# A change to a kernel

A Trainium2 kernel in raw Bass. Each change is traced through the code before it is run; then its result is given, and at the end why.

## The inputs

From the reference program:

~~~python
kernel_name = 'mk_adaln_ffn_d1_seqx_r4_637a3e'
_drawn_inputs = setup_inputs
def setup_inputs(seed: int=0):
    np.random.seed(seed)
    _w = jnp.asarray
    def _rec_inputs():
        import jax
        import jax.numpy as jnp
        _rk = jax.random.key(seed)
        x = -0.000125 + 0.9999 * jax.random.normal(jax.random.fold_in(_rk, 1), (32, 64, 256), jnp.float32)
        _lenS = 64 - jax.random.randint(jax.random.fold_in(_rk, 7), (32,), 0, max(1, 64 // 4) + 1, jnp.int32)
        _lenS2 = 64 - jax.random.randint(jax.random.fold_in(_rk, 8), (32,), 0, max(1, 64 // 4) + 1, jnp.int32)
        cond_1024 = jax.random.uniform(jax.random.fold_in(_rk, 11), (32, 256), jnp.float32, 0.0, 0.999927)
        return (x, cond_1024)
    x, cond_1024 = _rec_inputs()
    def _L0_cond_setup():
        import jax, jax.numpy as jnp
        import numpy as np
        DT = 0.001
        key = jax.random.key(seed)
        k1, k2 = jax.random.split(key)
        inputs = jax.random.normal(k1, (16, 512, 256), dtype=jnp.float32)
        initial_state = jax.random.uniform(k2, (16, 256), dtype=jnp.float32)
        return {'inputs': inputs, 'initial_state': initial_state}
    _L0_cond_all = _L0_cond_setup()
    _L0_cond_in = {k: v for k, v in _L0_cond_all.items() if k in ()}
    del _L0_cond_all
    def _L0_ffn_setup():
        import jax, jax.numpy as jnp
        import numpy as np
        HID, FFN, E, K = (256, 1024, 8, 2)
        CAP_FACTOR = 1.25
        key = jax.random.key(seed)
        k1, k2, k3, k4 = jax.random.split(key, 4)
        B, T = (4, 512)
        x = jax.random.normal(k1, (B, T, HID), dtype=jnp.float32)
        router_w = jax.random.normal(k2, (E, HID), dtype=jnp.float32) * 0.02
        w1 = jax.random.normal(k3, (E, HID, FFN), dtype=jnp.float32) * 0.02
        w2 = jax.random.normal(k4, (E, FFN, HID), dtype=jnp.float32) * 0.02
        return {'x': x, 'router_w': router_w, 'w1': w1, 'w2': w2}
    _L0_ffn_all = _L0_ffn_setup()
    _L0_ffn_in = {k: v for k, v in _L0_ffn_all.items() if k in ('router_w', 'w1', 'w2')}
    del _L0_ffn_all
    return {'x': x, 'cond_1024': cond_1024, 'L0_ffn_router_w': _L0_ffn_in['router_w'], 'L0_ffn_w1': _L0_ffn_in['w1'], 'L0_ffn_w2': _L0_ffn_in['w2']}
def setup_inputs(seed=0):
    import zlib
    import numpy as np
    out = dict(_drawn_inputs(seed))
    spreads = {}
    factors = {}
    for name, (base, spread) in spreads.items():
        noise = np.random.default_rng([zlib.crc32(name.encode()), seed]).standard_normal(out[name].shape)
        drawn = base * np.exp(spread * noise) if base else spread * noise
        out[name] = jnp.asarray(drawn.astype(out[name].dtype))
    for name, factor in factors.items():
        out[name] = (out[name] * factor).astype(out[name].dtype)
    return out
~~~

## The kernel

This version passes the check below. Parts that the changes do not touch are left out, as marked.

~~~python
from contextlib import ExitStack
import concourse.bass as bass
import numpy as np
from concourse import mybir
F32 = mybir.dt.float32
F32R = mybir.dt.float32r
BF16 = mybir.dt.bfloat16
I32 = mybir.dt.int32
U32 = mybir.dt.uint32
ALU = mybir.AluOpType
ACT = mybir.ActivationFunctionType
AX_X = mybir.AxisListType.X
P = 128
DT = np.float32(0.001)
SPIKE = float(np.float32(1.0) / DT)
TOP_K = 2
CAP_FACTOR = 1.25
HALF_ULP = 2.0 ** -25
RUN_MAX = 0.49
FAR = 4096.0
def adaln_ffn_kernel(nc, x, cond, router_w, w1, w2, out):
    B, T, H = x.shape
    E, _, FFN = w1.shape
    N = B * T
    TILES = N // P
    BPT = P // T
    KC = H // P
    FC = FFN // P
    CAP = max(1, int(CAP_FACTOR * N / E * TOP_K))
    ST = 2
    SLOTS = ST * P
    PAIRS = P
    EVENTS = P
    JM = 8
    D = E // 2
    INFO = PAIRS + JM + 2
    X_MAX = RUN_MAX / (T * float(DT)) - 0.05
    PARTS = ((0, 10), (10, TILES))
    WARM_START = 8
    WARM = (3, 3, 1)
    POOL_TILES = 1
    XG = TILES // 2
    GW = 2 * H
# ... lines 44 to 47 left out
    with ExitStack() as ctx:
        def sb(name, shape, dt=F32):
            return ctx.enter_context(nc.sbuf_tensor(name, shape, dt))
        def psum(name, shape, dt=F32):
            return ctx.enter_context(nc.psum_tensor(name, shape, dt))
        def sem(name):
            return ctx.enter_context(nc.semaphore(name))
# ... lines 55 to 84 left out
        RING = 4
        rate = sb("rate", [P, RING, 2, H])
        theta_tok = sb("theta_tok", [P, TILES, H])
        XW = H + 4
# ... lines 89 to 93 left out
        before = sb("before", [P, TILES + 1])
# ... lines 95 to 98 left out
        slot_info = sb("slot_info", [P, ST, 3])
        chan = sb("chan", [P, ST, JM])
        chan_hit = sb("chan_hit", [P, ST, JM])
        hits = sb("hits", [P, ST])
# ... lines 103 to 116 left out
        places = sb("places", [P, ST, 2 * E])
# ... lines 118 to 126 left out
        PI = 4
# ... lines 128 to 140 left out
        WR = 4
# ... lines 142 to 159 left out
        NV = 1 + 1 + ST + 1 + 2 * ST * E
# ... lines 161 to 186 left out
        GQ = 4
        NQ = TILES // GQ
        V = 28
# ... lines 190 to 203 left out
        small_in = sem("small_in")
        x_in = [sem(f"x_in{i}") for i in range(XG)]
        w2_in = [sem(f"w2_in{i}") for i in range(E)]
        copied = sem("copied")
        vec = sem("vec")
        theta_set = sem("theta_set")
        thetas = sem("thetas")
# ... lines 211 to 285 left out
        CUM = [bank[i] for i in range(3)]
        DIF = [bank[3 + i] for i in range(3)]
        TH = [bank[6 + i] for i in range(2)]
# ... lines 289 to 291 left out
        info_ps = bank[6][:, 32:32 + ST * 3].rearrange("p (t i) -> p t i", t=ST)
        keyed_ps = [bank[2 + t][:, 0:H] for t in range(ST)]
        logit_s = bank[4][:, 0:ST * E].rearrange("p (t e) -> p t e", t=ST)
        rank_ps_s = bank[5][:, 0:ST * 2 * E].rearrange("p (t e) -> p t e", t=ST)
# ... lines 296 to 298 left out
        MAP = [bank[i][:, 0:INFO] for i in (0, 1, 6, 7)]
        OUT = [bank[t][:, 0:H] for t in range(ST)]
        HID = [[bank[2], bank[3]], [bank[4], bank[5]]]
        Y = [bank[6][:, 0:H], bank[7][:, 0:H]]
        CH = FC // 2
# ... lines 304 to 311 left out
        def _(sp):
            sp.dma_start(cond3[:, :], cond.unsqueeze(0).to_broadcast([3, B, H])).then_inc(small_in, 16)
            for g in range(XG):
                sp.dma_start(x_sb[:, 2 * g:2 * g + 2, :], x_tiles[:, 2 * g:2 * g + 2, :]).then_inc(x_in[g], 16)
            for e in range(E):
# ... lines 317 to 319 left out
                if e == 1:
                    for g in range(XG):
                        sp.wait_ge(x_in[g], 16)
                    sp.dma_start(out_tiles, x_sb[:, :, :]).then_inc(copied, 16)
# ... lines 324 to 367 left out
            def numbers(out, pattern, base=0, step=0):
                return g.iota(out, pattern, base=base, channel_multiplier=step,
                              allow_small_or_imprecise_dtypes=True)
# ... lines 371 to 375 left out
            g.memset(x_bound[:, :], -X_MAX).then_inc(masks, 1)
            g.memset(before[:, 0:1], 0.0).then_inc(masks, 1)
            numbers(place[:, :], [[1, EVENTS]]).then_inc(masks, 1)
            numbers(eight[:, :], [[1, JM]]).then_inc(masks, 1)
            numbers(part[:, :], [[0, 1]], step=1).then_inc(masks, 1)
            numbers(slot_no[:, :], [[P, ST]], step=1).then_inc(masks, 1)
            numbers(desc[:, :], [[-1, E]], E).then_inc(masks, 1)
            g.memset(first_two[:, :], 0.0).then_inc(consts, 1)
            g.memset(faults[:, 1:2], 0.0).then_inc(masks, 1)
            for e in range(E):
                g.memset(slot_map[:, :, e, INFO - 1:INFO], float(e % 2 * H) - FAR).then_inc(masks, 1)
            pool.wait_ge(consts, 10)
            g.memset(first_two[:, 0:1], 1.0).then_inc(masks, 1)
            g.memset(first_two[:, E + 1:E + 2], 1.0).then_inc(masks, 1)
            pool.wait_ge(slot1_set, 1)
            for k in range(KC):
                g.affine_select(out=key_diag[:, k, :], in_=slot1[:, k * P:(k + 1) * P], compare_op=ALU.is_equal,
                                fill=0.0, base=0, pattern=[[-1, P]], channel_multiplier=1).then_inc(masks, 1)
            for d in range(D):
                g.memset(w1_got[:, d, :], 0.0).then_inc(cleared, 1)
            pool.wait_ge(cleared, D)
            pool.wait_ge(slots_set, 2)
            for j in range(TILES - POOL_TILES, TILES):
                g.tensor_scalar(to_slot[:, j, :], slot1[:, :], slot_of[:, j:j + 1], None, ALU.is_equal).then_inc(slotted2, 1)
            def split_w2(e):
                pool.wait_ge(w2_hi_set, e + 1)
                if e >= 2:
                    pool.wait_ge(y_ready, e - 1)
                g.tensor_tensor(w2_lo[:, e % 2, :, :], w2_sb[:, e % WR, :, :], w2_hi[:, e % 3, :, :],
                                ALU.subtract).then_inc(w2_lo_set[e], 1)
            def map_pairs(e):
                for t in range(ST):
                    ins = g.tensor_scalar(slot_map[:, t, e, 0:PAIRS], slot1[:, 0:PAIRS], pair_at[:, t, e:e + 1],
                                          None, ALU.is_equal)
                ins.then_inc(pairs_mapped, 1)
            def gather(d):
                pool.wait_ge(indexed, d + 1)
                g.indirect_dma_start(
                    out=w1_got[:, d, :], out_offset=None, in_=w1_rows[:, :],
                    in_offset=bass.IndirectOffsetOnAxis(ap=w1_index[:, d:d + 1], axis=0),
                    bounds_check=E * H - 1, oob_is_err=False, compute_op=ALU.bypass).then_inc(w1_in[d], 16)
            split_w2(0)
            pool.wait_ge(pair_at_set, 1)
            for e in range(1, 4):
                map_pairs(e)
            gather(0)
            map_pairs(4)
            map_pairs(5)
            gather(1)
            map_pairs(6)
            map_pairs(7)
            gather(2)
            gather(3)
            split_w2(3)
            split_w2(5)
            pool.wait_ge(copied, 16)
            for t in range(ST):
                pool.wait_ge(out_set, t + 1)
                g.indirect_dma_start(
                    out=out_rows[:, :], out_offset=bass.IndirectOffsetOnAxis(ap=out_index[:, t:t + 1], axis=0),
                    in_=ffn_out[:, t, :], in_offset=None, bounds_check=N - 1, oob_is_err=False,
                    compute_op=ALU.add).then_inc(added, 16)
            pool.wait_ge(added, 16 * ST)
        MASKS = 30
        @block.tensor
        def _(pe):
            def keep_warm(n):
                for _ in range(n):
                    nc.tensor.matmul(bank[2][:, 0:4 * P], ones_b[:, :],
                                     ones_b[:, :].unsqueeze(1).to_broadcast([P, 4, P]), start=True, stop=True)
            def spread_theta(g):
                if g >= 2:
                    pe.wait_ge(theta_out, g - 1)
                for i in range(2):
                    j = 2 * g + i
                    mm = nc.tensor.matmul(TH[g % 2][:, i * H:(i + 1) * H],
                                          spread[:, BPT * j:BPT * (j + 1), :].rearrange("k b t -> k (b t)"),
                                          theta3[:, :], start=True, stop=True)
                mm.then_inc(thetas, 1)
            def cumulate(g):
                pe.wait_ge(rates, g + 1)
                if g >= 3:
                    pe.wait_ge(floored, g - 2)
                nc.tensor.matmul(CUM[g % 3][:, 0:GW], cum_seq[:, :],
                                 rate[:, g % RING, :, :].rearrange("p j c -> p (j c)"),
                                 start=True, stop=True).then_inc(cums, 1)
            def difference(g):
                pe.wait_ge(floored, g + 1)
                if g == 2:
                    pe.wait_ge(router_out, 1)
                if g >= 3:
                    pe.wait_ge(counted, 2 * (g - 2))
                nc.tensor.matmul(DIF[g % 3][:, 0:GW], step_seq[:, :],
                                 floors[:, g % RING, :, :].rearrange("p j c -> p (j c)"),
                                 start=True, stop=True).then_inc(diffs, 1)
            def count_active(part):
                lo, hi = PARTS[part]
                pe.wait_ge(act_set, part + 1)
                pe.wait_ge(masks, MASKS)
                if part == 0:
                    pe.wait_ge(theta_out, XG)
                nc.tensor.matmul(within_ps[:, lo:hi], cum_tile[:, :], active[:, lo:hi], start=True, stop=True)
                nc.tensor.matmul(total_ps_s[:, lo:hi], ones_b[:, :], active[:, lo:hi], start=True, stop=True).then_inc(prefixed, 1)
            pe.wait_ge(ones_set, 1)
            keep_warm(WARM_START)
            pe.wait_ge(few_in, 16)
            pe.wait_ge(masks, 6)
            for k in range(KC):
                mm = nc.tensor.transpose(bank[5][:, k * E:(k + 1) * E], router_rows[:, k * P:(k + 1) * P], ident[0:E, 0:E])
            mm.then_inc(router_t, 1)
            keep_warm(4)
            pe.wait_ge(theta_set, 1)
            spread_theta(0)
            spread_theta(1)
            for g in range(XG):
                cumulate(g)
                if g + 2 < XG:
                    spread_theta(g + 2)
                if g:
                    difference(g - 1)
            count_active(0)
            difference(XG - 1)
            def compact_tile(j):
                if j < TILES - POOL_TILES:
                    pe.wait_ge(slotted, j + 1)
                else:
                    pe.wait_ge(slotted2, j + 1 - (TILES - POOL_TILES))
                for k in range(KC):
                    mm = nc.tensor.matmul(slotsT_ps[k], spikes[:, j, k * P:(k + 1) * P], to_slot[:, j, :],
                                          start=(j == 0), stop=(j == TILES - 1))
                return mm
            for j in range(4):
                compact_tile(j)
            count_active(1)
            for j in range(4, TILES):
                mm = compact_tile(j)
            mm.then_inc(compactT, 1)
            pe.wait_ge(router3_set, 1)
            pe.wait_ge(info_set, len(PARTS))
            def take_info(t):
                for j in range(TILES):
                    mm = nc.tensor.matmul(info_ps[:, t, :], to_slot[:, j, t * P:(t + 1) * P], spikes[:, j, H:H + 3],
                                          start=(j == 0), stop=(j == TILES - 1))
                mm.then_inc(informed, 1)
            take_info(0)
            pe.wait_ge(spikesT_out, 1)
            pe.wait_ge(spikesT_out2, 1)
            for t in range(ST):
                for i, k in ((i, k) for i in range(3) for k in range(KC)):
                    mm = nc.tensor.matmul(logit_s[:, t, :], spikesT[:, k, t * P:(t + 1) * P], router3[:, i, k, :],
                                          start=(i == 0 and k == 0), stop=(i == 2 and k == KC - 1))
            mm.then_inc(logits, 1)
            take_info(1)
            for t in range(ST):
                for k in range(KC):
                    mm = nc.tensor.matmul(keyed_ps[t][:, k * P:(k + 1) * P], spikesT[:, k, t * P:(t + 1) * P],
                                          key_diag[:, k, :], start=True, stop=True)
            mm.then_inc(keyed_mm, 1)
            def count_slots(dst, src):
                for t in range(ST):
                    mm = nc.tensor.matmul(dst[:, t, :], cum_tile[:, :], src[:, t, :], start=True, stop=(t == 0))
                    for before_t in range(t):
                        mm = nc.tensor.matmul(dst[:, t, :], ones_b[:, :], src[:, before_t, :],
                                              start=False, stop=(before_t == t - 1))
                return mm
            pe.wait_ge(chose, TOP_K)
            count_slots(rank_ps_s, chosen).then_inc(ranked, 1)
            nc.tensor.matmul(place_ps[:, 0, :], ones_b[:, :], zeros_b[:, :], start=True, stop=False)
            pe.wait_ge(routes, 1)
            for t in range(ST):
                if t:
                    nc.tensor.matmul(place_ps[:, t, :], ones_b[:, :], routed[:, 0, :], start=True, stop=False)
                for u in range(ST):
                    nc.tensor.matmul(place_ps[:, t, 1::2], ones_b[:, :], routed[:, u, 0::2],
                                     start=False, stop=False, skip_group_check=True)
                mm = nc.tensor.matmul(place_ps[:, t, :], cum_tile[:, :], routed[:, t, :], start=False, stop=True)
            mm.then_inc(placed, 1)
            def make_map(d):
                n = 0
                for e in (2 * d, 2 * d + 1):
                    pe.wait_ge(maps_set, e + 1)
                    if e:
                        pe.wait_ge(pairs_mapped, e)
                    for edge in (from_start, from_end):
                        for t in range(ST):
                            mm = nc.tensor.matmul(MAP[d], edge[:, t, e, :], slot_map[:, t, e, :],
                                                  start=(n == 0), stop=(n == 4 * ST - 1))
                            n += 1
                mm.then_inc(mapped, 1)
            def take_pairs():
                pe.wait_ge(info_set2, 1)
                for e in range(E):
                    for t in range(ST):
                        mm = nc.tensor.matmul(pair_ps[:, e, :], slot_map[:, t, e, 0:PAIRS], pair_info[:, t, :, e],
                                              start=(t == 0), stop=(t == ST - 1))
                mm.then_inc(pair_mm, 1)
            def hidden(d):
                pe.wait_ge(w1_in[d], 16)
                pe.wait_ge(map_out, d + 1)
                for half in range(2):
                    if d >= 2:
                        pe.wait_ge(h_done, 4 * (d - 2) + 2 + half + 1)
                    for i in range(CH):
                        f = half * CH + i
                        mm = nc.tensor.matmul(HID[d % 2][half][:, i * PAIRS:(i + 1) * PAIRS],
                                              w1_got[:, d, f * P:(f + 1) * P], ev_pair[:, d, :], start=True, stop=True)
                    mm.then_inc(h_ready, 1)
            def project(e):
                d = e // 2
                if e >= 2:
                    pe.wait_ge(y_set, e - 1)
                    if e % 2:
                        pe.wait_ge(y_hi_set, d)
                else:
                    pe.wait_ge(map_out, 3 + e)
                pe.wait_ge(w2_hi_set, e + 1)
                for f in range(FC):
                    if f % CH == 0:
                        pe.wait_ge(h_done, 4 * d + f // CH + 1)
                    nc.tensor.matmul(Y[e % 2], hT_hi[:, d % 2, f, :], w2_hi[:, e % 3, f, :],
                                     start=(f == 0), stop=False)
                pe.wait_ge(w2_lo_set[e], 1)
                for f in range(FC):
                    nc.tensor.matmul(Y[e % 2], hT_hi[:, d % 2, f, :], w2_lo[:, e % 2, f, :],
                                     start=False, stop=False)
                for f in range(FC):
                    if f % CH == 0:
                        pe.wait_ge(h_lo_set, 2 * d + f // CH + 1)
                    mm = nc.tensor.matmul(Y[e % 2], hT_lo[:, d % 2, f, :], w2_hi[:, e % 3, f, :],
                                          start=False, stop=(f == FC - 1))
                mm.then_inc(y_ready, 1)
            def combine(d):
                pe.wait_ge(paired, d + 1)
                if d == D - 1:
                    pe.wait_ge(y_set, 2 * d + 2)
                    for t in range(ST):
# ... lines 612 to 682 left out
        def _(act):
            act.dma_start(router_rows[:, :], router_w).then_inc(few_in, 16)
            def take_theta(g):
                act.wait_ge(thetas, g + 1)
                nc.scalar.copy(theta_tok[:, 2 * g:2 * g + 2, :].rearrange("p j c -> p (j c)"), TH[g % 2][:, 0:GW]).then_inc(theta_out, 1)
            def take_spikes(g):
                act.wait_ge(diffs, g + 1)
                for i in range(2):
                    j = 2 * g + i
                    nc.scalar.activation(spikes[:, j, 0:H], DIF[g % 3][:, i * H:(i + 1) * H], ACT.Copy,
                                         accum_out=count[:, j:j + 1]).then_inc(counted, 1)
            for g in range(XG):
                take_theta(g)
                if g >= 3:
                    take_spikes(g - 3)
            for g in range(XG - 3, XG):
                take_spikes(g)
            act.wait_ge(warm_set, 1)
            nc.scalar.activation(warm[:, 1:2], warm[:, 0:1], ACT.Exp).then_inc(warmed, 1)
            def round_w2(e):
                act.wait_ge(w2_in[e], 16)
                if e >= 3:
                    act.wait_ge(y_ready, e - 2)
                nc.scalar.copy(w2_hi[:, e % 3, :, :], w2_sb[:, e % WR, :, :]).then_inc(w2_hi_set, 1)
            def take_map(d):
                act.wait_ge(info_out, d + 1)
                nc.scalar.copy(ev_pair[:, d, :], MAP[d][:, 0:PAIRS]).then_inc(map_out, 1)
            def gelu(d):
                if d >= 2:
                    act.wait_ge(y_ready, 2 * (d - 1))
                for dst in (hT_hi, hT):
                    for half in range(2):
                        act.wait_ge(h_ready, 2 * d + half + 1)
                        nc.scalar.activation(dst[:, d % 2, half * CH:(half + 1) * CH, :].rearrange("p f n -> p (f n)"),
                                             HID[d % 2][half][:, 0:CH * PAIRS], ACT.Gelu, scale=SPIKE).then_inc(h_done, 1)
# ... lines 718 to 721 left out
            act.wait_ge(shift_set, 1)
            nc.scalar.activation(expo[:, :, :], shifted[:, :, :], ACT.Exp).then_inc(exps, 1)
            act.wait_ge(warmed, 1)
            nc.scalar.activation(warm[:, 2:3], warm[:, 0:1], ACT.Gelu).then_inc(warmed, 1)
            round_w2(2)
            act.wait_ge(informed, ST)
            act.wait_ge(masks, MASKS)
            nc.scalar.activation(to_slot[:, :, :].rearrange("p j s -> p (j s)"), x_sb[:, :, :].rearrange("p j c -> p (j c)"),
                                 ACT.Relu, bias=x_bound[:, 0:1], accum_out=faults[:, 0:1]).then_inc(x_seen, 1)
            for d in range(D - 1):
                take_map(d)
            gelu(0)
            round_w2(3)
            take_map(D - 1)
            gelu(1)
            round_w2(4)
            round_w2(5)
            gelu(2)
            round_w2(6)
            round_w2(7)
            gelu(3)
            for t in range(ST):
                act.wait_ge(combined, ST * (D - 1) + t + 1)
                nc.scalar.copy(ffn_out[:, t, :], OUT[t]).then_inc(out_set, 1)
            act.wait_ge(added, 16 * ST)
            act.wait_ge(verdict_set, 1)
            with act.If(act.value_load(verdict[0:1, 0:1]) != P * NV):
                act.sem_inc(h_act, 1)
                with act.Fori(0, TILES) as j:
                    act.wait_ge(g_max, j + 1)
                    nc.scalar.activation(g_e[:, :], logit, ACT.Exp, bias=g_one[:, 1:2]).then_inc(g_exps, 1)
                with act.Fori(0, E * NQ) as step:
                    for f in range(FC):
                        act.wait_ge(h_mm, step * FC + f + 1)
                        if f == 0:
                            act.wait_ge(y_mm, step + 1)
                        nc.scalar.activation(g_h[:, f, :], bank[f % 2][:, 0:GQ * P], ACT.Gelu).then_inc(h_act, 1)
        @block.vector
        def _(dve):
            v = nc.vector
            steps = [0]
            def link(ins):
                steps[0] += 1
                ins.then_inc(vec, 1)
                dve.wait_ge(vec, steps[0])
            def loose(ins):
                steps[0] += 1
                ins.then_inc(vec, 1)
            v.memset(warm[:, 0:1], 0.0).then_inc(warm_set, 1)
            loose(v.memset(carry_f[:, :], 1.0))
            dve.wait_ge(masks, 3)
            loose(v.tensor_copy(spread[:, :, :], ident3[:, :].unsqueeze(2).to_broadcast([3 * B, B, T])))
            dve.wait_ge(small_in, 16)
            link(v.tensor_scalar(theta[:, :], cond3[:, :], -1.0, 1.0, ALU.mult, ALU.add))
            link(v.tensor_scalar(theta[:, :], theta[:, :], -HALF_ULP, None, ALU.add))
            link(v.tensor_copy(theta_hi[:, :], theta[:, :]))
            link(v.tensor_tensor(theta_r[:, :], theta[:, :], theta_hi[:, :], ALU.subtract))
            link(v.tensor_copy(theta_mid[:, :], theta_r[:, :]))
            loose(v.tensor_copy(theta3[0:B, :], theta_hi[0:B, :]))
            loose(v.tensor_copy(theta3[B:2 * B, :], theta_mid[B:2 * B, :]))
            v.tensor_tensor(theta3[2 * B:, :], theta_r[2 * B:, :], theta_mid[2 * B:, :], ALU.subtract).then_inc(theta_set, 1)
            def take_rates(g):
                dve.wait_ge(x_in[g], 16)
                v.tensor_scalar(rate[:, g % RING, :, :], x_sb[:, 2 * g:2 * g + 2, :], 0.0, float(DT),
                                ALU.max, ALU.mult).then_inc(rates, 1)
            def mark_active(part):
                lo, hi = PARTS[part]
                dve.wait_ge(counted, hi)
                v.tensor_scalar(active[:, lo:hi], count[:, lo:hi], 0.5, None, ALU.is_gt).then_inc(act_set, 1)
                v.tensor_copy(spikes[:, lo:hi, H + 2], count[:, lo:hi]).then_inc(info_set, 1)
            def take_slots(part, maps=()):
                lo, hi = PARTS[part]
                dve.wait_ge(act_set, part + 1)
                dve.wait_ge(masks, MASKS)
                dve.wait_ge(prefixed, part + 1)
                loose(v.tensor_tensor_scan(before[:, lo + 1:hi + 1], carry[:, lo:hi], total_ps_s[:, lo:hi],
                                           before[:, lo:lo + 1] if part else 0.0, ALU.mult, ALU.add))
                for j in maps[0:1]:
                    map_slots(j)
                dve.wait_ge(vec, steps[0])
                loose(v.tensor_tensor(rank_t[:, lo:hi], within_ps[:, lo:hi], before[:, lo:hi], ALU.add))
                for j in maps[1:2]:
                    map_slots(j)
                dve.wait_ge(vec, steps[0])
                v.tensor_tensor(slot_of[:, lo:hi], rank_t[:, lo:hi], active[:, lo:hi], ALU.mult).then_inc(slots_set, 1)
                for j in maps[2:3]:
                    map_slots(j)
                dve.wait_ge(slots_set, part + 1)
            def map_slots(j):
                v.tensor_scalar(to_slot[:, j, :], slot1[:, :], slot_of[:, j:j + 1], None, ALU.is_equal).then_inc(slotted, 1)
            take_rates(0)
            take_rates(1)
            dve.wait_ge(router_t, 1)
            v.tensor_copy(routerT[:, :, :], bank[5][:, 0:KC * E].rearrange("p (k e) -> p k e", k=KC)).then_inc(router_out, 1)
            for g in range(XG):
                dve.wait_ge(cums, g + 1)
                dve.wait_ge(theta_out, g + 1)
                if g >= RING:
                    dve.wait_ge(diffs, g - RING + 1)
                v.tensor_tensor(floors[:, g % RING, :, :].rearrange("p j c -> p (j c)"), CUM[g % 3][:, 0:GW],
                                theta_tok[:, 2 * g:2 * g + 2, :].rearrange("p j c -> p (j c)"), ALU.is_ge).then_inc(floored, 1)
                if g + 2 < XG:
                    take_rates(g + 2)
                dve.wait_ge(vec, steps[0])
                if g == 0:
                    dve.wait_ge(router_out, 1)
                    loose(v.tensor_scalar(router_s[:, :, :], routerT[:, :, :], SPIKE, None, ALU.mult))
                if g == 1:
                    loose(v.tensor_copy(router3[:, 0, :, :], router_s[:, :, :]))
                if g == 2:
                    loose(v.tensor_tensor(router_r[:, :, :], router_s[:, :, :], router3[:, 0, :, :], ALU.subtract))
                if g == 3:
                    loose(v.tensor_copy(router3[:, 1, :, :], router_r[:, :, :]))
                if g == 4:
                    v.tensor_tensor(router3[:, 2, :, :], router_r[:, :, :], router3[:, 1, :, :], ALU.subtract).then_inc(router3_set, 1)
                if g == XG - 2:
                    mark_active(0)
            take_slots(0)
            for j in range(4):
                map_slots(j)
            mark_active(1)
            for j in range(4, 7):
                map_slots(j)
            take_slots(1, maps=(7, 8, 9))
            for j in range(10, TILES - POOL_TILES):
                map_slots(j)
            loose(v.tensor_scalar(unused[:, :], slot_no[:, :], before[:, TILES:TILES + 1], FAR, ALU.is_ge, ALU.mult))
            dve.wait_ge(compactT, 1)
            v.tensor_copy(spikesT[:, 1, :], slotsT_ps[1]).then_inc(spikesT_out2, 1)
            dve.wait_ge(logits, 1)
            link(v.tensor_reduce(top_l[:, :], logit_s, AX_X, ALU.max))
            v.tensor_tensor(shifted[:, :, :], logit_s, top_l[:, :].unsqueeze(2).to_broadcast([P, ST, E]),
                            ALU.subtract).then_inc(shift_set, 1)
            dve.wait_ge(informed, ST)
            loose(v.tensor_copy(slot_info[:, :, :], info_ps))
            dve.wait_ge(exps, 1)
            for t in range(ST):
                loose(v.max(best[:, t, :], expo[:, t, :]))
            dve.wait_ge(vec, steps[0] - ST)
            loose(v.scalar_tensor_tensor(token_no[:, :], slot_info[:, :, 1], float(P), slot_info[:, :, 0], ALU.mult, ALU.add))
            dve.wait_ge(vec, steps[0] - 1)
            for t in range(ST):
                loose(v.max_index(best_at[:, t, :], best[:, t, :], expo[:, t, :]))
            dve.wait_ge(vec, steps[0] - ST)
            loose(v.tensor_tensor(inactive[:, :], token_no[:, :], slot_no[:, :], ALU.subtract))
            dve.wait_ge(vec, steps[0] - 1)
            for k in range(TOP_K):
                v.tensor_tensor(chosen[:, :, k * E:(k + 1) * E], eight[:, :].unsqueeze(1).to_broadcast([P, ST, E]),
                                best_at[:, :, k].unsqueeze(2).to_broadcast([P, ST, E]), ALU.is_equal).then_inc(chose, 1)
            dve.wait_ge(vec, steps[0])
            for t in range(ST):
                loose(v.tensor_scalar(base[:, t, :], first_two[:, :], inactive[:, t:t + 1], unused[:, t:t + 1], ALU.mult, ALU.add))
            dve.wait_ge(chose, TOP_K)
            dve.wait_ge(ranked, 1)
            dve.wait_ge(vec, steps[0])
            link(v.tensor_tensor(rank_s[:, :, :], rank_ps_s, base[:, :, :], ALU.add))
            link(v.scalar_tensor_tensor(kept[:, :, :], rank_s[:, :, :], float(CAP), chosen[:, :, :], ALU.is_le, ALU.mult))
            link(v.tensor_tensor(routed[:, :, 0:E], kept[:, :, 0:E], kept[:, :, E:2 * E], ALU.add))
            v.tensor_tensor(routed[:, :, E:2 * E], routed[:, :, 0:E],
                            slot_info[:, :, 2].unsqueeze(2).to_broadcast([P, ST, E]), ALU.mult).then_inc(routes, 1)
            dve.wait_ge(keyed_mm, 1)
            loose(v.max(chan[:, 0, :], keyed_ps[0]))
            dve.wait_ge(routes, 1)
            dve.wait_ge(placed, 1)
            v.tensor_tensor(pair_at[:, :, :], place_ps[:, :, 0:E], routed[:, :, 0:E], ALU.mult).then_inc(pair_at_set, 1)
            loose(v.tensor_tensor(ev_start[:, :, :], place_ps[:, :, E:2 * E], routed[:, :, E:2 * E], ALU.subtract))
            loose(v.tensor_copy(places[:, :, :], place_ps))
            loose(v.max(chan[:, 1, :], keyed_ps[1]))
            dve.wait_ge(vec, steps[0])
            for t in range(ST):
                loose(v.tensor_copy(slot_map[:, t, :, PAIRS:PAIRS + JM], chan[:, t, :].unsqueeze(1).to_broadcast([P, E, JM])))
            loose(v.tensor_copy(slot_map[:, :, :, PAIRS + JM], ev_start[:, :, :]))
            def make_maps(e):
                for t in range(ST):
                    v.tensor_scalar(from_start[:, t, e, :], place[:, :], ev_start[:, t, e:e + 1], None, ALU.is_ge)
                    ins = v.tensor_scalar(from_end[:, t, e, :], place[:, :], places[:, t, E + e:E + e + 1], -1.0, ALU.is_ge, ALU.mult)
                    if e == 0:
                        ins = v.tensor_scalar(slot_map[:, t, e, 0:PAIRS], slot1[:, 0:PAIRS], pair_at[:, t, e:e + 1], None, ALU.is_equal)
                ins.then_inc(maps_set, 1)
            def make_indices(d):
                one = lambda tile: tile[:, d:d + 1]
                dve.wait_ge(mapped, d + 1)
                link(v.tensor_scalar(one(nth), MAP[d][:, PAIRS + JM:PAIRS + JM + 1], -1.0, part[:, 0:1], ALU.mult, ALU.add))
                loose(v.tensor_scalar(one(ev_base), MAP[d][:, INFO - 1:INFO], 2 * d * H - 1 + FAR, None, ALU.add))
                v.scalar_tensor_tensor(nth_chan[:, d, :], eight[:, :], one(nth), MAP[d][:, PAIRS:PAIRS + JM],
                                       ALU.is_equal, ALU.mult, accum_out=one(ev_chan)).then_inc(info_out, 1)
                dve.wait_ge(info_out, d + 1)
                dve.wait_ge(vec, steps[0])
                v.tensor_scalar(one(w1_index), one(ev_chan), one(ev_base), 0.0, ALU.add, ALU.max).then_inc(indexed, 1)
            def split_w2(e):
                dve.wait_ge(w2_hi_set, e + 1)
                if e >= 2:
                    dve.wait_ge(y_ready, e - 1)
                v.tensor_tensor(w2_lo[:, e % 2, :, :], w2_sb[:, e % WR, :, :], w2_hi[:, e % 3, :, :],
                                ALU.subtract).then_inc(w2_lo_set[e], 1)
            def split_h(d):
                for half in range(2):
                    dve.wait_ge(h_done, 4 * d + 2 + half + 1)
                    at = (slice(None), d % 2, slice(half * CH, (half + 1) * CH), slice(None))
                    v.tensor_tensor(hT_lo[at], hT[at], hT_hi[at], ALU.subtract).then_inc(h_lo_set, 1)
            def take_y(e):
                d = e // 2
                dve.wait_ge(y_ready, e + 1)
                if e % 2 == 0:
                    v.tensor_scalar(y_even[:, d % 2, :], Y[0], pair_gate[:, e:e + 1], None, ALU.mult).then_inc(y_set, 1)
                else:
                    dve.wait_ge(y_set, e)
                    v.scalar_tensor_tensor(y[:, d % 2, :], Y[1], pair_gate[:, e:e + 1], y_even[:, d % 2, :],
                                           ALU.mult, ALU.add).then_inc(y_set, 1)
            def split_y(d):
                if d >= 2:
                    dve.wait_ge(combined, ST * (d - 1))
                v.scalar_tensor_tensor(y_hi[:, d % 2, :], Y[1], pair_gate[:, 2 * d + 1:2 * d + 2], y_even[:, d % 2, :],
                                       ALU.mult, ALU.add).then_inc(y_hi_set, 1)
                dve.wait_ge(y_hi_set, d + 1)
                dve.wait_ge(y_set, 2 * d + 2)
                v.tensor_tensor(y_lo[:, d % 2, :], y[:, d % 2, :], y_hi[:, d % 2, :], ALU.subtract).then_inc(y_lo_set, 1)
            make_maps(0)
            make_maps(1)
            make_maps(2)
            loose(v.tensor_tensor(out_index[:, :], token_no[:, :], unused[:, :], ALU.add))
            loose(v.tensor_tensor(top_sum[:, :], best[:, :, 0], best[:, :, 1], ALU.add))
            make_indices(0)
            loose(v.reciprocal(top_inv[:, :], top_sum[:, :]))
            make_maps(3)
            make_maps(4)
            dve.wait_ge(vec, steps[0])
            loose(v.tensor_tensor(gate1[:, :], best[:, :, 0], top_inv[:, :], ALU.mult))
            loose(v.tensor_tensor(gate2[:, :], best[:, :, 1], top_inv[:, :], ALU.mult))
            make_indices(1)
            make_maps(5)
            make_maps(6)
            for k, (dst, gate) in enumerate(((gates_a, gate1), (gates_b, gate2))):
                loose(v.tensor_tensor(dst[:, :, :], kept[:, :, k * E:(k + 1) * E],
                                      gate[:, :].unsqueeze(2).to_broadcast([P, ST, E]), ALU.mult))
            make_indices(2)
            make_maps(7)
            dve.wait_ge(vec, steps[0])
            link(v.tensor_tensor(gates[:, :, :], gates_a[:, :, :], gates_b[:, :, :], ALU.add))
            link(v.tensor_copy(pair_info[:, :, 0, :], gates[:, :, :]))
            link(v.tensor_tensor(gates_r[:, :, :], gates[:, :, :], pair_info[:, :, 0, :], ALU.subtract))
            link(v.tensor_copy(pair_info[:, :, 1, :], gates_r[:, :, :]))
            loose(v.tensor_scalar(pair_info[:, :, 3, :], slot_no[:, :].unsqueeze(2).to_broadcast([P, ST, E]), 1.0, None, ALU.add))
            v.tensor_tensor(pair_info[:, :, 2, :], gates_r[:, :, :], pair_info[:, :, 1, :], ALU.subtract).then_inc(info_set2, 1)
            split_h(0)
            split_w2(1)
            make_indices(3)
            dve.wait_ge(pair_mm, 1)
            link(v.tensor_copy(pairs[:, :, :], pair_ps))
            loose(v.tensor_tensor(pair_slot[:, :], pairs[:, 0::2, 3], pairs[:, 1::2, 3], ALU.add))
            link(v.tensor_tensor(pair_a[:, :], pairs[:, :, 0], pairs[:, :, 1], ALU.add))
            link(v.tensor_tensor(pair_gate[:, :], pair_a[:, :], pairs[:, :, 2], ALU.add))
            take_y(0)
            def map_out_slots(d):
                v.tensor_scalar(to_out[:, d, :], slot1[:, :], pair_slot[:, d:d + 1], None, ALU.is_equal).then_inc(paired, 1)
            map_out_slots(0)
            split_w2(2)
            split_h(1)
            take_y(1)
            split_y(0)
            for d in range(1, D):
                map_out_slots(d)
            take_y(2)
            split_w2(4)
            split_h(2)
            C = 1
            link(v.tensor_scalar(in_range[:, :], cond3[:, :], 0.0, None, ALU.is_ge))
            link(v.scalar_tensor_tensor(theta_r[:, :], cond3[:, :], 1.0, in_range[:, :], ALU.is_lt, ALU.mult))
            link(v.tensor_reduce(theta[:, 0:1], theta_r[:, :], AX_X, ALU.add))
            loose(v.tensor_scalar(faults[0:3 * B, C:C + 1], theta[:, 0:1], -1.0, float(H), ALU.mult, ALU.add))
            C += 1
            loose(v.tensor_scalar(faults[:, C:C + 1], before[:, TILES:TILES + 1], -float(SLOTS), None, ALU.add))
            C += 1
            take_y(3)
            split_y(1)
            take_y(4)
            split_w2(6)
            split_h(3)
            take_y(5)
            split_y(2)
            split_w2(7)
            link(v.tensor_scalar(chan_hit[:, :, :], chan[:, :, :], 0.0, None, ALU.is_gt))
            link(v.tensor_reduce(hits[:, :], chan_hit[:, :, :], AX_X, ALU.add))
            loose(v.tensor_tensor(faults[:, C:C + ST], hits[:, :], slot_info[:, :, 2], ALU.not_equal))
            C += ST
            for ends, room in ((0, PAIRS), (E, EVENTS)):
                loose(v.tensor_scalar(faults[:, C:C + ST * E].rearrange("p (t e) -> p t e", t=ST),
# ... lines 1009 to 1011 left out
            dve.wait_ge(x_seen, 1)
            dve.wait_ge(vec, steps[0])
            take_y(6)
            link(v.tensor_scalar(fine[:, :], faults[:, :], 0.0, None, ALU.is_le))
# ... lines 1016 to 1022 left out
            with dve.If(dve.value_load(verdict[0:1, 0:1]) != P * NV):
# ... lines 1024 to 1027 left out
                def set_up(ins):
                    setup[0] += 1
                    ins.then_inc(turned_out, 1)
                    dve.wait_ge(turned_out, setup[0])
# ... lines 1032 to 1037 left out
                with dve.Fori(0, TILES) as j:
                    done = [0]
                    def link(ins):
                        done[0] += 1
                        ins.then_inc(g_vec, 1)
                        dve.wait_ge(g_vec, j * V + done[0])
                    one = lambda n: g_one[:, n:n + 1]
                    dve.wait_ge(gx_in, j * 16 + 16)
                    v.tensor_scalar(g_rate[:, :], g_x[:, :], 0.0, float(DT), ALU.max, ALU.mult).then_inc(g_rates, 1)
                    dve.wait_ge(g_cums, j + 1)
                    for k in range(KC):
# ... lines 1049 to 1064 left out
                    dve.wait_ge(g_logits, j + 1)
                    link(v.tensor_reduce(one(0), logit, AX_X, ALU.max))
                    v.tensor_scalar(one(1), one(0), -1.0, None, ALU.mult).then_inc(g_max, 1)
                    dve.wait_ge(g_exps, j + 1)
                    link(v.tensor_reduce(one(2), g_e[:, :], AX_X, ALU.max))
                    link(v.scalar_tensor_tensor(g_key[:, :], g_e[:, :], one(2), desc[:, :], ALU.is_equal, ALU.mult))
                    link(v.tensor_reduce(one(3), g_key[:, :], AX_X, ALU.max))
                    link(v.tensor_scalar(g_oh[:, 0:E], desc[:, :], one(3), None, ALU.is_equal))
                    link(v.scalar_tensor_tensor(g_e2[:, :], g_oh[:, 0:E], -2.0, g_e[:, :], ALU.mult, ALU.add))
                    link(v.tensor_reduce(one(4), g_e2[:, :], AX_X, ALU.max))
                    link(v.scalar_tensor_tensor(g_key[:, :], g_e2[:, :], one(4), desc[:, :], ALU.is_equal, ALU.mult))
                    link(v.tensor_reduce(one(5), g_key[:, :], AX_X, ALU.max))
                    v.tensor_scalar(g_oh[:, E:2 * E], desc[:, :], one(5), None, ALU.is_equal).then_inc(g_hot, 1)
                    link(v.tensor_tensor(one(6), one(2), one(4), ALU.add))
# ... lines 1079 to 1101 left out
_INS = ["x", "cond_1024", "L0_ffn_router_w", "L0_ffn_w1", "L0_ffn_w2"]
_OUTS = [((32, 64, 256), "float32")]
def kernel(**inputs):
# ... lines 1105 to 1110 left out
    for name in _INS:
        a = _np.ascontiguousarray(inputs[name])
        arrays[f"in_{name}_dram"] = a
        args.append(nc.dram_tensor(f"in_{name}_dram", a.shape, _mybir.dt.from_np(a.dtype), kind="ExternalInput").ap())
    for i, (shape, dtype) in enumerate(_OUTS):
        dt = _mybir.dt.from_np(_np.dtype(dtype))
        args.append(nc.dram_tensor(f"out_{i}_dram", shape, dt, kind="ExternalOutput").ap())
# ... lines 1118 to 1121 left out
~~~

## The check

Each version is built for the chip and then run in the instruction-level simulator with its race detector on. The run must end, and the outputs must be finite and agree with the reference within bounds. A version can fail by a data race, a semaphore race, a deadlock, NaN or inf, wrong values, a read of memory that it has not written, or a refusal by the build. The simulator fills memory that was never written with NaN and refuses most reads of bytes that still belong to an earlier tile.

## Change 1, to the kernel above

~~~diff
--- before.py
+++ after.py
@@ -488,12 +488,13 @@
             spread_theta(0)
             spread_theta(1)
             for g in range(XG):
+                if g == XG - 1:
+                    count_active(0)
                 cumulate(g)
                 if g + 2 < XG:
                     spread_theta(g + 2)
                 if g:
                     difference(g - 1)
-            count_active(0)
             difference(XG - 1)
             def compact_tile(j):
                 if j < TILES - POOL_TILES:
@@ -834,9 +835,10 @@
                     loose(v.tensor_copy(router3[:, 1, :, :], router_r[:, :, :]))
                 if g == 4:
                     v.tensor_tensor(router3[:, 2, :, :], router_r[:, :, :], router3[:, 1, :, :], ALU.subtract).then_inc(router3_set, 1)
+                if g == XG - 3:
+                    mark_active(0)
                 if g == XG - 2:
-                    mark_active(0)
-            take_slots(0)
+                    take_slots(0)
             for j in range(4):
                 map_slots(j)
             mark_active(1)
@@ -880,16 +882,17 @@
             v.tensor_tensor(routed[:, :, E:2 * E], routed[:, :, 0:E],
                             slot_info[:, :, 2].unsqueeze(2).to_broadcast([P, ST, E]), ALU.mult).then_inc(routes, 1)
             dve.wait_ge(keyed_mm, 1)
-            loose(v.max(chan[:, 0, :], keyed_ps[0]))
+            for t in range(ST):
+                loose(v.max(chan[:, t, :], keyed_ps[t]))
             dve.wait_ge(routes, 1)
             dve.wait_ge(placed, 1)
             v.tensor_tensor(pair_at[:, :, :], place_ps[:, :, 0:E], routed[:, :, 0:E], ALU.mult).then_inc(pair_at_set, 1)
             loose(v.tensor_tensor(ev_start[:, :, :], place_ps[:, :, E:2 * E], routed[:, :, E:2 * E], ALU.subtract))
             loose(v.tensor_copy(places[:, :, :], place_ps))
-            loose(v.max(chan[:, 1, :], keyed_ps[1]))
-            dve.wait_ge(vec, steps[0])
+            dve.wait_ge(vec, steps[0] - 2)
             for t in range(ST):
                 loose(v.tensor_copy(slot_map[:, t, :, PAIRS:PAIRS + JM], chan[:, t, :].unsqueeze(1).to_broadcast([P, E, JM])))
+            dve.wait_ge(vec, steps[0] - ST - 1)
             loose(v.tensor_copy(slot_map[:, :, :, PAIRS + JM], ev_start[:, :, :]))
             def make_maps(e):
                 for t in range(ST):
~~~

### Trace

**1. The diff, hunk by hunk.**
- Hunk 1 (PE): `count_active(0)` moves from after the XG loop to the start of trip g = XG - 1, ahead of `cumulate(7)`. It touches `within_ps`, `total_ps_s`, `act_set`, `masks`, `theta_out` and `prefixed`.
- Hunk 2 (DVE): `mark_active(0)` moves from trip 6 to trip 5, and `take_slots(0)` from after the loop to trip 6. It touches `active`, `spikes[.., H+2]`, `before`, `rank_t`, `slot_of`, `counted`, `vec` and `slots_set`.
- Hunk 3 (DVE): the `chan[:, 1, :]` max moves up beside `chan[:, 0, :]`. The full `dve.wait_ge(vec, steps[0])` becomes `steps[0] - 2`, and a new wait at `steps[0] - ST - 1` comes before the last slot_map copy.

**2. Sizes.** N = 32·64 = 2048, so TILES = 16, XG = 8, PARTS = (0,10),(10,16), H = 256, ST = 2, E = 8.

**3. Can trip 5 of DVE block for ever?** `mark_active(0)` does `dve.wait_ge(counted, hi)` with hi = 10, so `take_spikes(0..4)` must finish. ACT runs `take_spikes(4)` after `take_theta(7)`, and it needs diffs >= 5, which `difference(4)` supplies. PE trip 5 is `cumulate(5)`, `spread_theta(7)`, `difference(4)`.
- `cumulate(5)` needs rates 6 and floored 3, both reached.
- `spread_theta(7)` needs theta_out 6. ACT reaches `take_theta(5)` after `take_spikes(1)`, which needs only diffs 2.
- `difference(4)` needs floored 5 and counted 4, both earlier.

Nothing there depends on floors(6), so counted reaches 10 and DVE moves on. `take_rates(7)` was already issued in that trip.

**4. Can trip 6 of DVE and trip 7 of PE wait on each other?** DVE floors(6) needs cums 7. `cumulate(6)` needs rates 7 and floored 4, which hold. `take_slots(0)` then waits for prefixed 1. PE finishes `difference(5)` (floored 6, counted 6) and enters trip 7 at `count_active(0)`. That needs act_set 1 (DVE trip 5), masks 30 and theta_out 8. `take_theta(7)` preceded `take_spikes(4)`, so theta_out is already 8. The printed masks increments come from the pool queue, whose visible waits there are on `consts` and `slot1_set`. DVE increments neither, so no circle is seen. DVE goes on to trip 7 with cums 8: `cumulate(7)` needs floored 5. The order runs through.

**5. Does the earlier count meet another user of its PSUM bank?** The lines that place `within_ps` and `total_ps_s` are left out. The printed guard `pe.wait_ge(theta_out, XG)` concerns TH, banks 6 and 7, and `info_ps` starts at column 32 of bank 6, just past two 16-column areas. If they are there, the following writes miss them: `cumulate(7)` uses bank 1, `difference(6)` bank 3 and `difference(7)` bank 4. The next write, `count_active(1)`, waits for act_set 2, which DVE issues after `take_slots(0)` has ended on `dve.wait_ge(slots_set, part + 1)`. On the printed lines, no collision.

**6. Are the inputs of the earlier `take_slots(0)` ready?** `carry_f` was set before the loop, and each trip has `dve.wait_ge(vec, steps[0])`. `before[:, 0:1]` is under masks 30. `active[:, 0:10]` is under act_set 1. `compact_tile` still follows `map_slots`, which stays behind floors(7). These close.

**7. Is `keyed_ps[1]` complete when its max moves up?** `keyed_mm` is incremented by the last matmul over both t, and DVE waits on it first. The read touches bank 3. PE may at that time be writing `place_ps`, whose bank is left out. The printed neighbours `rank_ps_s` (bank 5) and `logit_s` (bank 4) are elsewhere. Not decided by the printed lines.

**8. Count `vec` through hunk 3.** Let s be steps[0] before the chan loop.
- chan t=0: s+1; chan t=1: s+2.
- `pair_at` increments `pair_at_set`, not vec.
- `ev_start`: s+3.
- `loose(v.tensor_copy(places[:, :, :], place_ps))`: s+4.
- `dve.wait_ge(vec, steps[0] - 2)` waits for s+2, so both chan writes are done. The two slot_map copies of chan are covered and become s+5 and s+6.
- `dve.wait_ge(vec, steps[0] - ST - 1)` waits for s+6-3 = s+3, so ev_start is done. The last slot_map copy becomes s+7.

The old wait came after all four writes, so it covered `places` too. The new pair stops at s+3.

**9. Who reads `places`, and under which wait?** `make_maps(0)` is the next call. For t = 0 it issues `from_start` from `ev_start[:, t, e:e + 1]`, covered by s+3. It then issues `from_end` with `places[:, t, E + e:E + e + 1]` as pointer scalar, column 8 of `places`, written by s+4. `make_maps` contains no wait, and between the definitions and its call there are only defs. The first later DVE wait is `dve.wait_ge(mapped, d + 1)` in `make_indices(0)`, after `make_maps(0..2)` have all read `places`.

**10. Does queue order close that read?** The Trainium skill says that on the Vector engine the pipeline drain does not make a same-engine read-after-write safe, and names a per-partition scalar operand as a stale case. It also reports that one intervening instruction removed the staleness when measured. Here three slot_map copies and one `from_start` intervene, so the values may well be right. The race check asks for an ordering, though, and semaphores carry it. The kernel treats distance as no substitute: `top_inv` is followed by ten or more instructions from `make_maps(3)` and `make_maps(4)`, and still gets `dve.wait_ge(vec, steps[0])` before `gate1`. The new s+3 wait itself guards `ev_start` across three instructions. `places` has no such wait, so its write and the `from_end` read are unordered.

**11. Other reads after the weakened wait.** `pair_at` is read in `make_maps(0)`. It precedes `ev_start` on the same in-order queue, so the s+3 wait covers it. The slot_map columns are read by PE after `maps_set`, which comes from a later DVE instruction. Those hold.

**12. Weighing.** Hunks 1 and 2 trace through without a cycle. Hunk 3 leaves the `places` copy (s+4) unwaited before its use as a scalar in `from_end`, and this holds on every schedule because no wait exists in the code. The forecast is a data race on `places`; the unseen bank of `place_ps` is a lesser doubt of the same class. A pass remains possible if distance on the queue counts as order.

Verdict before the run: it fails with a data race (chance of passing: 13 in 100).

### Result

The version failed with a data race.

~~~text
RaceCondition: Single-core race (core 0)
READ(places) without proper synchronization with prior op WRITE(places) which is DVE instruction #82, but this READ is only synchronized with DVE instructions through #81.
Prior Instruction I-1461 : DVE TensorCopy out=[dt.float32@places_set:[[32, 128], [1, 32]]] in=[dt.float32@bank4_set+64:[[512, 128], [1, 32]]]  update:S[vec]++1
Current Instruction I-1468 : DVE TensorScalarPtr out=[dt.bfloat16@theta_tok_set+4096:[[8192, 128], [1, 128]]] in=[dt.bfloat16@place_set:[[128, 128], [1, 128]], dt.float32@places_set+8:[[32, 128], [1, 1]], -1] op0=AluOpType.is_ge reverse0=False op1=AluOpType.mult reverse1=False apply_transpose=False is_tensor_scalar_addr=False is_scalar_tensor_tensor=False is_tensor_tensor_scan=False negate_second_output=False 
~~~

## Trying a fix

Steps 8 and 9 found it. I-1461 (#82) is the `places` copy, s+4; I-1468 is `from_end` for t = 0, reading `places_set+8`. "Through #81" is the s+3 wait for `ev_start`. The repair makes that wait reach s+4.

~~~diff
--- before.py
+++ after.py
@@ -893,5 +893,5 @@
             for t in range(ST):
                 loose(v.tensor_copy(slot_map[:, t, :, PAIRS:PAIRS + JM], chan[:, t, :].unsqueeze(1).to_broadcast([P, E, JM])))
-            dve.wait_ge(vec, steps[0] - ST - 1)
+            dve.wait_ge(vec, steps[0] - ST)
             loose(v.tensor_copy(slot_map[:, :, :, PAIRS + JM], ev_start[:, :, :]))
             def make_maps(e):
~~~

With ST = 2 the patched wait asks for s+6-2 = s+4, so `ev_start` and `places` are both finished before `make_maps(0)`; the moved max and the split waits stay. The count is already issued by then, so it adds no deadlock. `chan` is covered at s+2 and `pair_at` lies earlier in the queue. The run got past the moved prefix work, and `place_ps` proved to be bank 4, clear of `keyed_ps[1]`. A later hidden fault is the remaining doubt. Chance of passing: 93 in 100.

The patched version passed the check.

The patched version passed, so the race on `places` is gone and no second fault showed; it was not run on a chip. The patch cures the fault and keeps all three hunks. It gives up one overlap: the last slot_map copy, which needs only `ev_start`, now also waits for `places`. A separate wait that reaches s+4, placed just before `make_maps(0)`, should serve too; it was not run. No hunk was run alone.

## Why change 1 failed

The rule, enforced by the message and followed by the code's own waits: a DVE read needs a semaphore wait that reaches the DVE write it depends on, or an explicit drain between the two. In the passing kernel `dve.wait_ge(vec, steps[0])` came after `places` and covered it.

On a chip, the Trainium skill's Vector engine page says the drain does not make a same-engine read-after-write safe, but reports that one intervening DVE op removed the staleness. Four intervene here, so likely only the checker objects; not run on a chip.

The trace in hindsight. Steps 8 to 10 decided it. Step 10 is false in "ten or more instructions from `make_maps(3)` and `make_maps(4)`": each issues two per t for two t, so eight in all. Step 7's open doubt is settled: the message puts the `places` source at `bank4_set+64`, so `place_ps` is in bank 4, while `keyed_ps[1]` is in bank 3. Step 5 rested on left-out placements of `within_ps` and `total_ps_s`, with a guess at bank 6. The patched version keeps hunks 1 and 2 and passed, which fits steps 3 to 6.

To carry over. When a full wait on a running counter is replaced by offset waits, number every increment since the old wait and check that each later reader, scalar operands included, has a wait reaching its own producer.
